# A change to a kernel

A Trainium2 kernel in raw Bass. Each change is traced through the code before it is run; then its result is given, and at the end why.

## The inputs

From the reference program:

~~~python
kernel_name = 'mk_macaron_d1_jaxref_r8_f81ab6'
~~~

The reference program's inputs, by name, type and shape:

~~~text
L0_attn_x: float32 [2, 1024, 128]
L0_attn_ln_g: float32 [2, 128]
L0_attn_ln_b: float32 [2, 128]
L0_attn_W_in: float32 [2, 256, 128]
L0_attn_b_in: float32 [2, 256]
L0_attn_W_h: float32 [2, 128, 128]
L0_attn_b_h: float32 [2, 128]
L0_attn_W_out: float32 [2, 128, 128]
L0_attn_b_out: float32 [2, 128]
L0_ffn_gate_w: float32 [8, 128]
L0_ffn_expert_gate: float32 [8, 352, 128]
L0_ffn_expert_up: float32 [8, 352, 128]
L0_ffn_expert_down: float32 [8, 128, 352]
L0_ffn_shared_gate: float32 [352, 128]
L0_ffn_shared_up: float32 [352, 128]
L0_ffn_shared_down: float32 [128, 352]
~~~

## The kernel

This version passes the check below. Parts that the changes do not touch are left out, as marked.

~~~python
from contextlib import ExitStack
import concourse.bass as bass
from concourse import mybir
F32 = mybir.dt.float32
F16 = mybir.dt.float16
U32 = mybir.dt.uint32
ALU = mybir.AluOpType
ACT = mybir.ActivationFunctionType
AX = mybir.AxisListType
P = 128
STEPS = 64
SEQS = 2
TOK = STEPS * SEQS
LAYERS = 2
EXPERTS = 8
FFNS = 1 + EXPERTS
START = 15
LAG = STEPS + 12
RING = 2 * STEPS
HALVES = 2 * STEPS
LEAD_HI, LEAD_LO = 3, 1
FIRST_SLOT = -10
BEHIND = 3
ROOM = 5.2
TAKEN = {8: 2, 10: 2.5, 11: 2, 15: 1.6, 21: 2, 23: 2.5, 24: 2, 27: 1.6, 36: 2, 39: 1.2, 43: 2, 46: 1.2}
DVE_BUSY = (13, 15, 25, 27, 39, 51)
EPS = 1e-5
GUARD = 1e-20
X_SCALE = 16.0
W_SCALE = 64.0
UNSCALE = 1.0 / (X_SCALE * W_SCALE)
H_SCALE = 16384.0
H_GRID = H_SCALE / 2048
ROUND = 1.5 * 2 ** 23 * H_GRID
SLOTS = 12
STATE = SEQS * SLOTS
COPIES = 4
C_STEP = 7
HI, LO = 5, 11
GATE, GATE_STEP, INVERSE = 3, 8, 8
FACTORS = (0.0, -1.0 / H_SCALE, H_SCALE / 2, 0.0, 1.0, 1.0, -1.0, 2.0 / H_SCALE, 0.0, -H_SCALE, -0.5, 0.0)
Z_SCALE = H_SCALE * W_SCALE
GATE_FLOOR = -1.0 + 2.0 ** -24
PIECES = 8
AT_IN1 = dict(stats_x=1, moments_x=2, y=10, gate0=26, gate1=27,
              inverse0=28, inverse1=36, inverse2=44, inverse3=45, inverse4=58, inverse5=62,
              inverse6=66, inverse7=69,
              rstd_x=3, rstd_y=4, biased=12, saved=40,
              turned=17, project_v=21, project_b=21, project_u=23, normed=14, affine=18, gate_tanh=24)
# ... lines 50 to 53 left out
AT_JOIN = dict(read_out=55, x=55)
AT_FFN = dict(
# ... lines 56 to 58 left out
           turned=87, logits=93, high=88, full=89, logits_copied=96),
    b=dict(stats=56, moments=57, normed=70, low=79, top_logit=83, total=93, inv_total=94,
           top_probs=98, top_index=100, inv_pair=107,
           rstd=58, exps=84, probs=95, pair=99, mix=108,
           turned=73, logits=79, high=74, full=75, logits_copied=82))
IN1 = dict(
    dve=["stats_x", "moments_x", "y", "gate0", "gate1", *(f"inverse{n}" for n in range(PIECES))],
    pool=["eps_x", "rstd_x", "var_y", "eps_y", "rstd_y", "biased", "saved"],
    pe=["turned", "projected"],
    act=["normed", "affine", "gate_tanh"])
IN2 = dict(
    dve=["y", "stats_y", "moments_y", "normed", "gate0", "inverse0", "gate1",
         *(f"inverse{n}" for n in range(1, PIECES))],
    pool=["biased", "eps_y", "rstd_y"],
    pe=["read_out", "turned", "projected"],
    act=["affine", "gate_tanh"])
JOIN = dict(dve=["x"], pool=[], pe=["read_out"], act=[])
FFN_IN = dict(
    dve=["stats", "moments", "normed", "top_logit", "total", "inv_total", "top_probs",
         "top_index", "inv_pair"],
    pool=["eps", "rstd", "shifted", "exps", "probs", "pair", "guarded", "weights", "index_f",
          "first", "second", "mix"],
    pe=["turned", "logits"],
    act=["high", "full", "logits_copied"])
class Window:
    def __init__(self, n):
        self.static = n
    def parity(self, d):
        return (self.static + d) % 2
    def tile(self, d):
        return self.static + d
    def active(self, d, tiles):
        return 0 <= self.static + d < tiles
    def count(self, per, d, c, layer=0):
        return max(per * (self.static + d) + c, 0)
class Stage:
    def __init__(self, steps, sems):
        self.steps, self.sem = steps, sems
    def past(self, win, eng, step, d):
        steps = self.steps[eng]
        return win.count(len(steps), d, steps.index(step) + 1)
def macaron(nc, x, ln_g, ln_b, w_in, b_in, b_vh, b_h_row, w_h, w_out, b_out, gate_w, expert_gate,
            expert_up, expert_down, shared_gate, shared_up, shared_down, out):
    T = x.shape[1]
    TILES = T // STEPS
    F = shared_down.shape[0]
    CHUNKS = -(-F // P)
    CH = [min(P, F - c * P) for c in range(CHUNKS)]
    JOBS = FFNS * CHUNKS
    FIRST, LAST = -2, TILES + 2
    with ExitStack() as ctx:
        def sb(name, shape, dt=F32):
            return ctx.enter_context(nc.sbuf_tensor(name, shape, dt))
        def sem(name):
            return ctx.enter_context(nc.semaphore(name))
# ... lines 114 to 136 left out
        x0 = [sb(f"x0_{q}", [TOK, P]) for q in range(2)]
        acc_a = [sb(f"acc_a{q}", [TOK, P]) for q in range(2)]
        x1 = [sb(f"x1_{q}", [TOK, P]) for q in range(2)]
        x2 = [sb(f"x2_{q}", [TOK, P]) for q in range(2)]
# ... lines 141 to 148 left out
        y1 = sb("y1", [TOK, P])
        hist = sb("hist", [P, (RING - LAG + 2 * (RING + RING - LAG) + STEPS) * STATE], F16)
        coef = [[sb(f"coef{l}{q}", [P, TOK, SLOTS]) for q in range(2)] for l in range(LAYERS)]
# ... lines 152 to 154 left out
        u_tanh = [sb(f"u_tanh{l}", [P, TOK]) for l in range(LAYERS)]
        xn = [sb(f"xn{l}", [TOK, P]) for l in range(LAYERS)]
        xaT = [sb(f"xaT{l}", [P, TOK]) for l in range(LAYERS)]
        st = {s: sb(f"st_{s}", [TOK, 6]) for s in ("x", "y0", "y1", "fa", "fb")}
        mv = {s: sb(f"mv_{s}", [TOK, 2]) for s in ("x", "y0", "y1", "fa", "fb")}
        ve = {s: sb(f"ve_{s}", [TOK, 1]) for s in ("x", "y0", "y1", "fa", "fb")}
        rs = {s: sb(f"rs_{s}", [TOK, 1]) for s in ("x", "y0", "y1", "fa", "fb")}
        fn = {h: sb(f"fn_{h}", [TOK, P]) for h in "ab"}
        fT = {h: sb(f"fT_{h}", [P, TOK]) for h in "ab"}
        rt = {h: {n: sb(f"rt_{n}_{h}", [TOK, w], U32 if n == "index" else F32)
                  for n, w in dict(logits=8, top=8, shifted=8, exps=8, total=1, inv=1, probs=8,
                                   ptop=8, index=8, pair=1, guarded=1, ipair=1, weights=2,
                                   index_f=2, first=8, second=8).items()} for h in "ab"}
        zb = [[ctx.enter_context(nc.psum_tensor(f"zb{l}{q}", [P, 512], F32)) for q in range(2)]
              for l in range(LAYERS)]
        gu = [ctx.enter_context(nc.psum_tensor(f"gu{q}", [P, 2, 2 * TOK], F32)) for q in range(2)]
        dn = [ctx.enter_context(nc.psum_tensor(f"dn{q}", [P, 512], F32)) for q in range(2)]
        w_loaded = sem("w_loaded")
        gw_loaded = sem("gw_loaded")
        G_PARTS = [(0, 1)] + [(e, min(e + 2, FFNS)) for e in range(1, FFNS, 2)]
        D_PARTS = [(0, 1)] + [(e, min(e + 4, FFNS)) for e in range(1, FFNS, 4)]
# ... lines 176 to 182 left out
        POOL_CONSTS = 5 + 2 + SLOTS + 6 + 4 + BEHIND + 2
        DVE_CONSTS = 13
# ... lines 185 to 196 left out
        def stage(name, steps):
            return Stage(steps, {e: sem(f"{name}_{e}") for e, s in steps.items() if s})
        in1, in2, join = stage("in1", IN1), stage("in2", IN2), stage("join", JOIN)
        ffn_in = {h: stage(f"ffn_in_{h}", FFN_IN) for h in "ab"}
        block = ctx.enter_context(nc.Block())
        def windows(run, first=FIRST):
            for n in range(first, LAST + 1):
                run(Window(n))
        def rnn_slot(win, k):
            g = win.static * STEPS + k // 2 - START
            return g if k % 2 == 0 and 0 <= g < T + LAG else None
        def layer_step(g, l):
            n = g - l * LAG
            return divmod(n, STEPS) if 0 <= n < T else None
        def h_count(g, l):
            return min(max(g - l * LAG, 0), T)
# ... lines 213 to 244 left out
        def jobs_at(win, k, at):
            for w in range(2):
                if halves(win, w):
                    for j in range(JOBS):
                        if at[j] == k - w * HALVES:
                            yield j, w, halves(win, w)
        def products_at(win, k):
            for w in range(2):
                if halves(win, w) and k % 2 == 0:
                    for j in range(JOBS):
                        passes = [p for p in range(6) if 2 * product_slots[j][p] == k - w * HALVES]
                        for g in range(2):
                            if [p for p in passes if p // 3 == g]:
                                yield j, w, halves(win, w), g, [p % 3 for p in passes if p // 3 == g]
        def splits_at(win, k, lead):
            if win.static in (-2, -1):
                for e in range(FFNS):
                    if begin[max(e * CHUNKS - lead, 0)] == k + (win.static + 1) * HALVES:
                        yield e
        def wide(win, w, e):
            n = win.static + w
            return 0 <= n <= TILES or n == TILES + 1 and e < FFNS // 2 + 1
        def halves(win, w):
            return [(h, d) for h, d in (("a", w + 1), ("b", w - 3)) if win.active(d, TILES)]
        def span(on):
            return slice(0 if on[0][0] == "a" else TOK, 2 * TOK if on[-1][0] == "b" else TOK)
        def at_step(buf, t):
            return buf[:, SEQS * t:SEQS * (t + 1), :].rearrange("p s c -> p (s c)")
        def place(g, l):
            return (l * RING + (g - l * LAG) % RING) * STATE
        def states(g, on, slot):
            at = place(g, on[0])
            step = place(g, 1) - at if len(on) > 1 else STATE
            return hist[:, at:at + len(on) * step].rearrange("p (l x) -> p l x", l=len(on))[:, :, slot:STATE:SLOTS]\
                .unsqueeze(3).to_broadcast([P, len(on), SEQS, COPIES])
        cols = {"a": slice(0, TOK), "b": slice(TOK, 2 * TOK)}
        rows = [slice(e * F + c * P, e * F + c * P + CH[c]) for e in range(FFNS) for c in range(CHUNKS)]
        @block.sync
        def _(sp):
            def window(win):
                d = 2
                if win.active(d, TILES):
                    sp.wait_ge(acc_done["a"], win.count(FFNS, 0, 1))
                    sp.wait_ge(ffn_in["a"].sem["dve"], ffn_in["a"].past(win, "dve", "normed", d - 1))
                    for s in range(SEQS):
                        t = win.tile(d)
                        src = x[s, bass.ds(t * STEPS, STEPS), :]
                        sp.dma_start(x0[win.parity(d)][s:TOK:SEQS, :], src)\
                          .then_inc(x_loaded, 16)
                d = -3
                if win.active(d, TILES):
                    sp.wait_ge(acc_done["b"], win.count(FFNS, d, FFNS))
                    sp.wait_ge(out_stored, win.count(32, d, 0))
                    for s in range(SEQS):
                        t = win.tile(d)
                        dst = out[s, bass.ds(t * STEPS, STEPS), :]
                        sp.dma_start(dst, acc_b[win.parity(d)][s:TOK:SEQS, :])\
                          .then_inc(out_stored, 16)
            window(Window(FIRST))
            sp.dma_start(gw[:], gate_w).then_inc(gw_loaded, 16)
            wd_v = wd[:].rearrange("p (e c) d -> p e c d", c=CHUNKS)
            def load_gate_up(n):
                a, b = G_PARTS[n]
                for g, shared, routed in ((0, shared_gate, expert_gate), (1, shared_up, expert_up)):
                    src = shared if n == 0 else routed[:, (a - 1) * F:(b - 1) * F]
                    sp.dma_start(w32[g][:, a * F:b * F], src).then_inc(g_loaded[n], 16)
# ... lines 311 to 341 left out
        def _(pool):
# ... lines 343 to 351 left out
            def recurrent_consts():
                for l in range(LAYERS):
                    pool.memset(hist[:, place(l * LAG - 1, l):place(l * LAG - 1, l) + STATE], 0.0).then_inc(consts_pool, 1)
                for slot, value in enumerate(FACTORS):
                    pool.memset(factors[:, slot:slot + 1], value).then_inc(consts_pool, 1)
                for q in range(2):
                    pool.memset(feed[q][:], 0.0).then_inc(consts_pool, 1)
                pool.wait_ge(consts_pool, 5 + 2 + SLOTS + 2)
                for q in range(2):
                    for slot, value in ((4, ROUND), (5, -ROUND)):
                        pool.memset(feed[q][:, :, :, slot], value).then_inc(consts_pool, 1)
            def gate_consts(n):
                l, q = divmod(n, 2)
                pool.tensor_copy(coef[l][q][:], factors[:].unsqueeze(1).to_broadcast([P, TOK, SLOTS]))\
                    .then_inc(consts_pool, 1)
            def token_consts():
                for q in range(BEHIND):
                    pool.memset(hidden[q][:, cols["b"]], 0.0).then_inc(consts_pool, 1)
                for q in range(2):
                    pool.memset(xs[q][:, :, cols["b"]], 0.0).then_inc(consts_pool, 1)
            def rstd(win, stg, name, d, moments, suffix=""):
                pool.wait_ge(stg.sem["dve"], stg.past(win, "dve", moments, d))
                pool.tensor_scalar(ve[name][:], mv[name][:, 1:2], EPS, None, ALU.add).then_inc(stg.sem["pool"], 1)
                pool.wait_ge(stg.sem["pool"], stg.past(win, "pool", "eps" + suffix, d))
                pool.tensor_tensor(rs[name][:], ve[name][:], minus_half[:], ALU.pow).then_inc(stg.sem["pool"], 1)
            def route(win, h, k, d, q):
                stg, r, at = ffn_in[h], rt[h], AT_FFN[h]
                if k == at["rstd"]:
                    rstd(win, stg, "f" + h, d, "moments")
                if k == at["exps"]:
                    pool.wait_ge(stg.sem["dve"], stg.past(win, "dve", "top_logit", d))
                    pool.tensor_scalar(r["shifted"][:], r["logits"][:], r["top"][:, 0:1], None,
                                       ALU.subtract).then_inc(stg.sem["pool"], 1)
                    pool.wait_ge(stg.sem["pool"], stg.past(win, "pool", "shifted", d))
                    pool.tensor_tensor(r["exps"][:], euler[:], r["shifted"][:], ALU.pow).then_inc(stg.sem["pool"], 1)
                if k == at["probs"]:
                    pool.wait_ge(stg.sem["dve"], stg.past(win, "dve", "inv_total", d))
                    pool.tensor_scalar(r["probs"][:], r["exps"][:], r["inv"][:], None, ALU.mult).then_inc(stg.sem["pool"], 1)
                if k == at["pair"]:
                    pool.wait_ge(stg.sem["dve"], stg.past(win, "dve", "top_probs", d))
                    pool.tensor_tensor(r["pair"][:], r["ptop"][:, 0:1], r["ptop"][:, 1:2], ALU.add).then_inc(stg.sem["pool"], 1)
                    pool.wait_ge(stg.sem["pool"], stg.past(win, "pool", "pair", d))
                    pool.tensor_scalar(r["guarded"][:], r["pair"][:], GUARD, None, ALU.add).then_inc(stg.sem["pool"], 1)
                if k == at["mix"]:
                    pool.wait_ge(stg.sem["dve"], stg.past(win, "dve", "inv_pair", d))
                    pool.tensor_scalar(r["weights"][:], r["ptop"][:, 0:2], r["ipair"][:], 0.5,
                                       ALU.mult, ALU.mult).then_inc(stg.sem["pool"], 1)
                    pool.tensor_copy(r["index_f"][:], r["index"][:, 0:2]).then_inc(stg.sem["pool"], 1)
                    pool.wait_ge(stg.sem["pool"], stg.past(win, "pool", "index_f", d))
                    for n, name in enumerate(("first", "second")):
                        pool.tensor_scalar(r[name][:], experts[:], r["index_f"][:, n:n + 1],
                                           r["weights"][:, n:n + 1], ALU.is_equal, ALU.mult).then_inc(stg.sem["pool"], 1)
                    pool.wait_ge(stg.sem["pool"], stg.past(win, "pool", "second", d))
                    pool.tensor_tensor(comb[h][q][:], r["first"][:], r["second"][:], ALU.add).then_inc(stg.sem["pool"], 1)
            def in_1(win, k, d):
                at = AT_IN1
                if k == at["rstd_x"]:
                    rstd(win, in1, "x", d, "moments_x", "_x")
                if k == at["rstd_y"]:
                    pool.wait_ge(in1.sem["pool"], in1.past(win, "pool", "rstd_x", d))
                    pool.tensor_scalar(mv["y0"][:, 1:2], mv["x"][:, 1:2], rs["x"][:, 0:1], rs["x"][:, 0:1],
                                       ALU.mult, ALU.mult).then_inc(in1.sem["pool"], 1)
                    pool.wait_ge(in1.sem["pool"], in1.past(win, "pool", "var_y", d))
                    pool.tensor_scalar(ve["y0"][:], mv["y0"][:, 1:2], EPS, None, ALU.add).then_inc(in1.sem["pool"], 1)
                    pool.wait_ge(in1.sem["pool"], in1.past(win, "pool", "eps_y", d))
                    pool.tensor_tensor(rs["y0"][:], ve["y0"][:], minus_half[:], ALU.pow).then_inc(in1.sem["pool"], 1)
                if k == at["biased"]:
                    pool.wait_ge(in1.sem["dve"], in1.past(win, "dve", "y", d))
                    pool.tensor_tensor(y0b[win.parity(d)][:], y0[:], bo[:, 0, :], ALU.add).then_inc(in1.sem["pool"], 1)
                if k == at["saved"]:
                    pool.wait_ge(in2.sem["pool"], in2.past(win, "pool", "biased", d - 2))
                    pool.tensor_tensor(x1[win.parity(d)][:], acc_a[win.parity(d)][:], bo[:, 1, :], ALU.add)\
                        .then_inc(in1.sem["pool"], 1)
            def in_2(win, k, d):
                at = AT_IN2
                if k == at["biased"]:
                    pool.wait_ge(in2.sem["dve"], in2.past(win, "dve", "y", d))
                    pool.wait_ge(in1.sem["pool"], in1.past(win, "pool", "saved", d))
                    pool.wait_ge(join.sem["dve"], join.past(win, "dve", "x", d - 2))
                    pool.tensor_tensor(y1b[win.parity(d)][:], y1[:], x1[win.parity(d)][:], ALU.add).then_inc(in2.sem["pool"], 1)
                if k == at["rstd_y"]:
                    rstd(win, in2, "y1", d, "moments_y", "_y")
            def window(win):
                for k in range(HALVES):
                    if win.static == -1:
                        if k == 0:
                            pool.wait_ge(w_loaded, 16 * 12)
                            recurrent_consts()
                        if k in (24, 40, 56, 72):
                            gate_consts((24, 40, 56, 72).index(k))
                        if k == 88:
                            token_consts()
                    if win.active(0, TILES):
                        in_1(win, k, 0)
                    if win.active(-1, TILES):
                        in_2(win, k, -1)
                    for h, d in (("b", -2), ("a", 2)):
                        if win.active(d, TILES):
                            route(win, h, k, d, win.parity(1))
            windows(window)
        @block.scalar
        def _(act):
            def split_high(e):
                for n, (a, b) in enumerate(G_PARTS):
                    if e == a:
                        act.wait_ge(g_loaded[n], 32)
                for g in range(2):
                    act.activation(w_hi[g][:, e * F:(e + 1) * F], w32[g][:, e * F:(e + 1) * F],
                                   ACT.Copy, scale=W_SCALE).then_inc(hi_made, 1)
            def recurrent_high():
                act.wait_ge(w_loaded, 16 * 12)
                act.activation(wh16[0][:], wh[:], ACT.Copy, scale=W_SCALE).then_inc(rnn_hi, 1)
                act.activation(wo16[0][:], wo[:], ACT.Copy, scale=W_SCALE).then_inc(rnn_hi, 1)
            def drive_in(win, stg, at, l, k, d):
                q = win.parity(d)
                if l == 0 and k == at["normed"]:
                    act.wait_ge(stg.sem["dve"], stg.past(win, "dve", "y", d))
                    act.wait_ge(stg.sem["pool"], stg.past(win, "pool", "rstd_y", d))
                    act.activation(xn[0][:], y0[:], ACT.Copy, scale=rs["y0"][:, 0:1]).then_inc(stg.sem["act"], 1)
                if k == at["affine"]:
                    act.wait_ge(stg.sem["pe"], stg.past(win, "pe", "turned", d))
                    act.activation(xaT[l][:], zb[l][q][:, 3 * TOK:4 * TOK], ACT.Identity,
                                       scale=lng[:, l:l + 1], bias=lnb[:, l:l + 1]).then_inc(stg.sem["act"], 1)
                if k == at["gate_tanh"]:
                    act.wait_ge(stg.sem["pe"], stg.past(win, "pe", "projected", d))
                    act.activation(u_tanh[l][:], zb[l][q][:, TOK:2 * TOK], ACT.Tanh, scale=0.5,
                                       bias=half_bu[:, l:l + 1]).then_inc(stg.sem["act"], 1)
            def ffn_input(win, h, k, d, bank):
                stg, at = ffn_in[h], AT_FFN[h]
                if k == at["high"]:
                    act.wait_ge(stg.sem["pe"], stg.past(win, "pe", "turned", d))
                    act.activation(xs[win.parity(1)][:, 0, cols[h]], bank[:, 3 * TOK:4 * TOK],
                                       ACT.Copy, scale=X_SCALE).then_inc(stg.sem["act"], 1)
                if k == at["full"]:
                    act.activation(fT[h][:], bank[:, 3 * TOK:4 * TOK], ACT.Copy).then_inc(stg.sem["act"], 1)
                if k == at["logits_copied"]:
                    act.wait_ge(stg.sem["pe"], stg.past(win, "pe", "logits", d))
                    act.activation(rt[h]["logits"][:], bank[:, 2 * TOK:2 * TOK + EXPERTS],
                                       ACT.Copy).then_inc(stg.sem["act"], 1)
            def window(win):
                if win.static == 0:
                    act.wait_ge(consts_dve, DVE_CONSTS)
                for k in range(HALVES):
                    for e in splits_at(win, k, LEAD_HI):
                        split_high(e)
                    if win.static == -1 and k == HALVES - 20:
                        recurrent_high()
                    g = rnn_slot(win, k)
                    for l in range(LAYERS):
                        if g is not None and layer_step(g, l):
                            d, t = layer_step(g, l)
                            act.wait_ge(z_ready[l], h_count(g, l) + 1)
                            z = zb[l][d % 2][:, SEQS * t:SEQS * (t + 1)]
                            c_slots = feed[g % 2][:, l, :, 1:C_STEP + 2:C_STEP]
                            act.activation(c_slots,
                                           z.unsqueeze(2).to_broadcast([P, SEQS, 2]), ACT.Tanh,
                                           scale=1.0 / Z_SCALE).then_inc(c_ready[l], 1)
                    for j, w, on in jobs_at(win, k, silu_at):
                        n, c = CH[j % CHUNKS], span(on)
                        act.wait_ge(gu_ready, win.count(JOBS, w + 1, j + 1))
                        act.activation(silu[win.parity(w + j)][0:n, c], gu[win.parity(w + j)][0:n, 0, c], ACT.Silu,
                                       scale=UNSCALE).then_inc(silu_ready, 1)
                    if win.active(0, TILES):
                        drive_in(win, in1, AT_IN1, 0, k, 0)
                    if win.active(-1, TILES):
                        drive_in(win, in2, AT_IN2, 1, k, -1)
                    if win.active(-2, TILES):
                        ffn_input(win, "b", k, -2, zb[1][win.parity(-2)])
                    if win.active(2, TILES):
                        ffn_input(win, "a", k, 2, zb[0][win.parity(1)])
            windows(window)
        @block.vector
        def _(dve):
            dve.memset(ones[:], Z_SCALE / W_SCALE).then_inc(consts_dve, 1)
            def biases():
# ... lines 527 to 540 left out
                for n in (1, 2):
                    dve.wait_ge(consts_dve, 7 + n)
                    dve.scalar_tensor_tensor(out=bias_rows[n][:], in0=bias_part[n][:], scalar=ident[:, n:n + 1],
                                             in1=bias_rows[n - 1][:], op0=ALU.mult, op1=ALU.add).then_inc(consts_dve, 1)
                dve.tensor_scalar(wi[:, :, P:2 * P], wi[:, :, P:2 * P], Z_SCALE, None, ALU.mult)\
                   .then_inc(consts_dve, 1)
                for n, (whole, half) in enumerate(((wh, wh16), (wo, wo16))):
                    dve.wait_ge(rnn_hi, n + 1)
                    dve.scalar_tensor_tensor(out=half[1][:], in0=whole[:], scalar=W_SCALE, in1=half[0][:],
                                             op0=ALU.mult, op1=ALU.subtract).then_inc(consts_dve, 1)
            def normalise(dst, src, name):
                return dve.tensor_scalar(dst[:], src[:], mv[name][:, 0:1], rs[name][:, 0:1],
                                         ALU.subtract, ALU.mult)
            def gate(win, stg, at, l, k, d):
                q = win.parity(d)
                for n in range(2):
                    if k == at[f"gate{n}"]:
                        part = slice(n * TOK // 2, (n + 1) * TOK // 2)
                        dve.wait_ge(stg.sem["act"], stg.past(win, "act", "gate_tanh", d))
                        dve.tensor_scalar(coef[l][q][:, part, GATE::GATE_STEP],
                                          u_tanh[l][:, part].unsqueeze(2).to_broadcast([P, TOK // 2, 2]),
                                          GATE_FLOOR, 1.0, ALU.max, ALU.add).then_inc(stg.sem["dve"], 1)
                for n in range(PIECES):
                    if k == at[f"inverse{n}"]:
                        part = slice(n * TOK // PIECES, (n + 1) * TOK // PIECES)
                        dve.wait_ge(stg.sem["dve"], stg.past(win, "dve", f"gate{2 * n // PIECES}", d))
                        dve.reciprocal(coef[l][q][:, part, INVERSE], coef[l][q][:, part, GATE]).then_inc(stg.sem["dve"], 1)
            def in_1(win, k, d):
                at = AT_IN1
                if k == at["stats_x"]:
                    dve.wait_ge(acc_done["a"], win.count(FFNS, d, FFNS))
                    dve.bn_stats(st["x"][:], acc_a[win.parity(d)][:]).then_inc(in1.sem["dve"], 1)
                if k == at["moments_x"]:
                    dve.wait_ge(in1.sem["dve"], in1.past(win, "dve", "stats_x", d))
                    dve.bn_aggr(mv["x"][:], st["x"][:]).then_inc(in1.sem["dve"], 1)
                if k == at["y"]:
                    dve.wait_ge(in1.sem["pool"], in1.past(win, "pool", "rstd_x", d))
                    normalise(y0, acc_a[win.parity(d)], "x").then_inc(in1.sem["dve"], 1)
                gate(win, in1, at, 0, k, d)
            def in_2(win, k, d):
                at = AT_IN2
                if k == at["y"]:
                    dve.wait_ge(in2.sem["pe"], in2.past(win, "pe", "read_out", d))
                    dve.wait_ge(in1.sem["pool"], in1.past(win, "pool", "biased", d))
                    dve.scalar_tensor_tensor(out=y1[:], in0=zb[1][win.parity(d)][:, 2 * TOK:3 * TOK],
                                             scalar=1.0 / Z_SCALE, in1=y0b[win.parity(d)][:],
                                             op0=ALU.mult, op1=ALU.add).then_inc(in2.sem["dve"], 1)
                if k == at["stats_y"]:
                    dve.wait_ge(in2.sem["dve"], in2.past(win, "dve", "y", d))
                    dve.bn_stats(st["y1"][:], y1[:]).then_inc(in2.sem["dve"], 1)
                if k == at["moments_y"]:
                    dve.wait_ge(in2.sem["dve"], in2.past(win, "dve", "stats_y", d))
                    dve.bn_aggr(mv["y1"][:], st["y1"][:]).then_inc(in2.sem["dve"], 1)
                if k == at["normed"]:
                    dve.wait_ge(in2.sem["pool"], in2.past(win, "pool", "rstd_y", d))
                    normalise(xn[1], y1, "y1").then_inc(in2.sem["dve"], 1)
                gate(win, in2, at, 1, k, d)
            def join_x(win, k, d):
                if k == AT_JOIN["x"]:
                    dve.wait_ge(join.sem["pe"], join.past(win, "pe", "read_out", d))
                    dve.wait_ge(in2.sem["pool"], in2.past(win, "pool", "biased", d))
                    dve.scalar_tensor_tensor(out=x2[win.parity(d)][:], in0=zb[1][win.parity(d)][:, 2 * TOK:3 * TOK],
                                             scalar=1.0 / Z_SCALE, in1=y1b[win.parity(d)][:],
                                             op0=ALU.mult, op1=ALU.add).then_inc(join.sem["dve"], 1)
            def ffn_input(win, h, k, d):
                stg, r, name, at = ffn_in[h], rt[h], "f" + h, AT_FFN[h]
                src = (x0 if h == "a" else x2)[win.parity(d)]
                if k == at["stats"]:
                    if h == "a":
                        dve.wait_ge(x_loaded, win.count(32, d, 32))
                    else:
                        dve.wait_ge(join.sem["dve"], join.past(win, "dve", "x", d))
                    dve.bn_stats(st[name][:], src[:]).then_inc(stg.sem["dve"], 1)
                if k == at["moments"]:
                    dve.wait_ge(stg.sem["dve"], stg.past(win, "dve", "stats", d))
                    dve.bn_aggr(mv[name][:], st[name][:]).then_inc(stg.sem["dve"], 1)
                if k == at["normed"]:
                    dve.wait_ge(stg.sem["pool"], stg.past(win, "pool", "rstd", d))
                    normalise(fn[h], src, name).then_inc(stg.sem["dve"], 1)
                if k == at["low"]:
                    dve.wait_ge(stg.sem["act"], stg.past(win, "act", "full", d))
                    dve.scalar_tensor_tensor(
                        out=xs[win.parity(1)][:, 1, cols[h]], in0=fT[h][:], scalar=X_SCALE,
                        in1=xs[win.parity(1)][:, 0, cols[h]], op0=ALU.mult, op1=ALU.subtract).then_inc(xs_low[h], 1)
                if k == at["top_logit"]:
                    dve.wait_ge(stg.sem["act"], stg.past(win, "act", "logits_copied", d))
                    dve.max(r["top"][:], r["logits"][:]).then_inc(stg.sem["dve"], 1)
                if k == at["total"]:
                    dve.wait_ge(stg.sem["pool"], stg.past(win, "pool", "exps", d))
                    dve.tensor_reduce(r["total"][:], r["exps"][:], AX.X, ALU.add).then_inc(stg.sem["dve"], 1)
                if k == at["inv_total"]:
                    dve.wait_ge(stg.sem["dve"], stg.past(win, "dve", "total", d))
                    dve.reciprocal(r["inv"][:], r["total"][:]).then_inc(stg.sem["dve"], 1)
                if k == at["top_probs"]:
                    dve.wait_ge(stg.sem["pool"], stg.past(win, "pool", "probs", d))
                    dve.max(r["ptop"][:], r["probs"][:]).then_inc(stg.sem["dve"], 1)
                if k == at["top_index"]:
                    dve.wait_ge(stg.sem["dve"], stg.past(win, "dve", "top_probs", d))
                    dve.max_index(r["index"][:], r["ptop"][:], r["probs"][:]).then_inc(stg.sem["dve"], 1)
                if k == at["inv_pair"]:
                    dve.wait_ge(stg.sem["pool"], stg.past(win, "pool", "guarded", d))
                    dve.reciprocal(r["ipair"][:], r["guarded"][:]).then_inc(stg.sem["dve"], 1)
            def split_low(e):
                for g in range(2):
                    dve.wait_ge(hi_made, 2 * e + g + 1)
                    part = slice(e * F, (e + 1) * F)
                    dve.scalar_tensor_tensor(out=w_lo[g][:, part], in0=w32[g][:, part],
                                             scalar=W_SCALE, in1=w_hi[g][:, part], op0=ALU.mult,
                                             op1=ALU.subtract).then_inc(lo_made, 1)
            def multiply(win, h, w, j):
                n, c = CH[j % CHUNKS], cols[h]
                if h == halves(win, w)[0][0]:
                    dve.wait_ge(silu_ready, win.count(JOBS, w + 1, j + 1))
                dve.scalar_tensor_tensor(out=hidden[j % BEHIND][0:n, c], in0=gu[win.parity(w + j)][0:n, 1, c],
                                         scalar=UNSCALE, in1=silu[win.parity(w + j)][0:n, c], op0=ALU.mult,
                                         op1=ALU.mult).then_inc(hid_ready[h], 1)
            def gather(win, h, w, d, e):
# ... lines 658 to 669 left out
                dve.scalar_tensor_tensor(out=acc[:], in0=dn[win.parity(w + e)][:, cols[h]], scalar=weight,
                                         in1=so_far[:], op0=ALU.mult, op1=ALU.add).then_inc(acc_done[h], 1)
            def window(win):
                for k in range(HALVES):
                    for e in splits_at(win, k, LEAD_LO):
                        split_low(e)
                    if win.static == -1 and k == HALVES - 20:
                        biases()
                    g = rnn_slot(win, k)
                    for l in range(LAYERS):
                        if g is not None and layer_step(g, l):
                            d, t = layer_step(g, l)
                            stg = (in1, in2)[l]
                            dve.wait_ge(c_ready[l], h_count(g, l) + 1)
                            if t == 0:
                                dve.wait_ge(stg.sem["dve"], stg.past(Window(d), "dve", "gate0", 0))
                            if t % (STEPS // PIECES) == 0:
                                piece = f"inverse{t // (STEPS // PIECES)}"
                                dve.wait_ge(stg.sem["dve"], stg.past(Window(d), "dve", piece, 0))
                            if g and l == 0 or g >= T:
                                dve.wait_ge(fed, g)
                            dve.tensor_tensor_scan(
                                out=hist[:, place(g, l):place(g, l) + STATE],
                                data0=at_step(coef[l][d % 2], t),
                                data1=feed[g % 2][:, l].rearrange("p s c -> p (s c)"),
                                initial=0.0, op0=ALU.mult, op1=ALU.add).then_inc(h_ready[l], 1)
                    for h in "ab":
                        for j, w, on in jobs_at(win, k, gather_at[h]):
                            for hh, d in on:
                                if hh == h:
                                    gather(win, h, w, d, j // CHUNKS)
                    for h in "ab":
                        for j, w, on in jobs_at(win, k, multiply_at[h]):
                            for hh, d in on:
                                if hh == h:
                                    multiply(win, h, w, j)
                    if win.active(0, TILES):
                        in_1(win, k, 0)
                    if win.active(-1, TILES):
                        in_2(win, k, -1)
                    if win.active(-2, TILES):
                        join_x(win, k, -2)
                        ffn_input(win, "b", k, -2)
                    if win.active(2, TILES):
                        ffn_input(win, "a", k, 2)
                    if g is not None:
                        on = [l for l in range(LAYERS) if layer_step(g + 1, l)]
                        for l in on:
                            if layer_step(g, l):
                                dve.wait_ge(h_ready[l], h_count(g, l) + 1)
                        if on:
                            h_slots = feed[(g + 1) % 2][:, on[0]:on[-1] + 1, :, 0:SLOTS:SLOTS // COPIES]
                            dve.tensor_tensor(h_slots, states(g, on, HI), states(g, on, LO), ALU.add)\
                               .then_inc(fed, 1)
            windows(window)
        @block.tensor
        def _(pe):
            pe.wait_ge(consts_pool, 5)
            def project(win, stg, at, l, k, d):
                bank = zb[l][win.parity(d)]
                if k == at["turned"]:
                    if l == 0 and win.active(d + 1, TILES):
                        pe.wait_ge(ffn_in["a"].sem["act"], ffn_in["a"].past(win, "act", "logits_copied", d + 1))
                    by = "act" if l == 0 else "dve"
                    pe.wait_ge(stg.sem[by], stg.past(win, by, "normed", d))
                    pe.transpose(bank[:, 3 * TOK:4 * TOK], xn[l][:], ident[:]).then_inc(stg.sem["pe"], 1)
                if k == at["project_v"]:
                    pe.wait_ge(stg.sem["act"], stg.past(win, "act", "affine", d))
                    pe.matmul(bank[:, 0:TOK], wi[:, l, P:2 * P], xaT[l][:], start=True, stop=False,
                              skip_group_check=True)
                if k == at["project_b"]:
# ... lines 741 to 745 left out
            def read_out(win, stg, at, l, k, d):
                if k == at["read_out"]:
                    q = win.parity(d)
                    if l == 0:
                        pe.wait_ge(ffn_in["b"].sem["act"], ffn_in["b"].past(win, "act", "logits_copied", d - 2))
                    pe.wait_ge(h_ready[l], win.count(STEPS, d, STEPS, l))
                    first = place(win.tile(d) * STEPS + l * LAG, l)
                    for n, (slot, w) in enumerate(((HI, 0), (HI, 1), (LO, 0))):
                        mm = pe.matmul(zb[1][q][:, 2 * TOK:3 * TOK], hist[:, first + slot:first + STEPS * STATE:SLOTS],
                                       wo16[w][:, l, :], start=(n == 0), stop=(n == 2), skip_group_check=True)
                    mm.then_inc(stg.sem["pe"], 1)
            def ffn_input(win, h, k, d, bank):
                stg, at = ffn_in[h], AT_FFN[h]
                if k == at["turned"]:
                    pe.wait_ge(stg.sem["dve"], stg.past(win, "dve", "normed", d))
                    pe.transpose(bank[:, 3 * TOK:4 * TOK], fn[h][:], ident[:]).then_inc(stg.sem["pe"], 1)
                if k == at["logits"]:
                    pe.wait_ge(stg.sem["act"], stg.past(win, "act", "full", d))
                    if win.static == FIRST:
                        pe.wait_ge(gw_loaded, 16)
                    pe.matmul(bank[:, 2 * TOK:2 * TOK + EXPERTS], fT[h][:], gw[:], start=True,
                                  stop=True, skip_group_check=True).then_inc(stg.sem["pe"], 1)
            def last_of(win, w, early):
                pairs = (("a", w + 1), ("b", w - 3))
                return [(h, d) for h, d in pairs
                        if win.active(d, TILES) or (early and win.static + d == TILES)]
# ... lines 772 to 815 left out
            def window(win):
                for k in range(HALVES):
                    if win.static == -1 and k == HALVES - 20:
                        pe.wait_ge(w_loaded, 16 * 12)
                        pe.wait_ge(consts_dve, DVE_CONSTS)
                        pe.wait_ge(consts_pool, POOL_CONSTS)
                    g = rnn_slot(win, k)
                    for l in range(LAYERS):
                        if g is not None and layer_step(g, l):
                            d, t = layer_step(g, l)
                            if t == 0:
                                stg = (in1, in2)[l]
                                pe.wait_ge(stg.sem["act"], stg.past(Window(d), "act", "gate_tanh", 0))
                            if g - l * LAG:
                                pe.wait_ge(h_ready[l], h_count(g, l))
                            z = zb[l][d % 2][:, SEQS * t:SEQS * (t + 1)]
                            for n, (slot, w) in enumerate(((HI, 0), (HI, 1), (LO, 0))):
                                mm = pe.matmul(z, wh16[w][:, l, :], hist[:, place(g - 1, l) + slot:place(g - 1, l) + STATE:SLOTS],
                                               start=False, stop=(n == 2), skip_group_check=True)
                            mm.then_inc(z_ready[l], 1)
                    for j, w, on, branch, passes in products_at(win, k):
                        gate_or_up(win, on, w, j, branch, passes)
                    for h in "ab":
                        for j, w, on in jobs_at(win, k, down_at[h]):
                            down(win, on, w, j, h)
                    if win.active(0, TILES):
                        project(win, in1, AT_IN1, 0, k, 0)
                    if win.active(-1, TILES):
                        read_out(win, in2, AT_IN2, 0, k, -1)
                        project(win, in2, AT_IN2, 1, k, -1)
                    if win.active(-2, TILES):
                        read_out(win, join, AT_JOIN, 1, k, -2)
                        ffn_input(win, "b", k, -2, zb[1][win.parity(-2)])
                    if win.active(2, TILES):
                        ffn_input(win, "a", k, 2, zb[0][win.parity(1)])
            windows(window)
def kernel(**inputs):
# ... lines 853 to 857 left out
    D = b_in.shape[1] // 2
    def turned(w):
        return w.transpose(2, 0, 1).reshape(w.shape[2], -1)
# ... lines 861 to 874 left out
    for name, v in arrays.items():
        maps[name] = np.ascontiguousarray(v)
        args.append(nc.dram_tensor(name, v.shape, mybir.dt.from_np(v.dtype), kind="ExternalInput").ap())
    args.append(nc.dram_tensor("out", a["L0_attn_x"].shape, F32, kind="ExternalOutput").ap())
# ... lines 879 to 882 left out
~~~

## The check

Each version is built for the chip and then run in the instruction-level simulator with its race detector on. The run must end, and the outputs must be finite and agree with the reference within bounds. A version can fail by a data race, a semaphore race, a deadlock, NaN or inf, wrong values, a read of memory that it has not written, or a refusal by the build. The simulator fills memory that was never written with NaN and refuses most reads of bytes that still belong to an earlier tile. The race detector takes semaphore waits and drains, with what follows from them, as order. Queue order serves between TensorE's matmuls and transposes, except in the row-tile case below; on another engine it does not order a compute instruction's write after an earlier compute instruction's read, whatever the distance. It also counts as data races, when nothing orders them, two engines on one PSUM bank and 32-partition quadrant, reads included; two matmuls from different row tiles of one tiling mode into one bank and quadrant; and two Pool instructions in which different Q7 cores both read or both write the same 16 partitions, the cores being counted from each operand's start partition. A wait on an engine's compute instruction covers its earlier compute instructions. Most reads of SBUF or PSUM bytes last written under another tensor's name are refused, padding included.

## Change 1, to the kernel above

~~~diff
--- before.py
+++ after.py
@@ -40,7 +40,7 @@
 GATE, GATE_STEP, INVERSE = 3, 8, 8
 FACTORS = (0.0, -1.0 / H_SCALE, H_SCALE / 2, 0.0, 1.0, 1.0, -1.0, 2.0 / H_SCALE, 0.0, -H_SCALE, -0.5, 0.0)
 Z_SCALE = H_SCALE * W_SCALE
-GATE_FLOOR = -1.0 + 2.0 ** -24
+GATE_GUARD = 1.0 - 2.0 ** -23
 PIECES = 8
 AT_IN1 = dict(stats_x=1, moments_x=2, y=10, gate0=26, gate1=27,
               inverse0=28, inverse1=36, inverse2=44, inverse3=45, inverse4=58, inverse5=62,
@@ -62,24 +62,23 @@
            rstd=58, exps=84, probs=95, pair=99, mix=108,
            turned=73, logits=79, high=74, full=75, logits_copied=82))
 IN1 = dict(
-    dve=["stats_x", "moments_x", "y", "gate0", "gate1", *(f"inverse{n}" for n in range(PIECES))],
+    dve=["stats_x", "moments_x", "y", *(f"inverse{n}" for n in range(PIECES))],
     pool=["eps_x", "rstd_x", "var_y", "eps_y", "rstd_y", "biased", "saved"],
     pe=["turned", "projected"],
-    act=["normed", "affine", "gate_tanh"])
+    act=["normed", "affine", "gate_tanh", "gate0", "gate1"])
 IN2 = dict(
-    dve=["y", "stats_y", "moments_y", "normed", "gate0", "inverse0", "gate1",
-         *(f"inverse{n}" for n in range(1, PIECES))],
-    pool=["biased", "eps_y", "rstd_y"],
+    dve=["y", "stats_y", "moments_y", *(f"inverse{n}" for n in range(PIECES))],
+    pool=["biased", "eps_y", "rstd_y", "shift"],
     pe=["read_out", "turned", "projected"],
-    act=["affine", "gate_tanh"])
+    act=["normed", "affine", "gate_tanh", "gate0", "gate1"])
 JOIN = dict(dve=["x"], pool=[], pe=["read_out"], act=[])
 FFN_IN = dict(
-    dve=["stats", "moments", "normed", "top_logit", "total", "inv_total", "top_probs",
+    dve=["stats", "moments", "top_logit", "total", "inv_total", "top_probs",
          "top_index", "inv_pair"],
-    pool=["eps", "rstd", "shifted", "exps", "probs", "pair", "guarded", "weights", "index_f",
+    pool=["eps", "rstd", "shift", "shifted", "exps", "probs", "pair", "guarded", "weights", "index_f",
           "first", "second", "mix"],
     pe=["turned", "logits"],
-    act=["high", "full", "logits_copied"])
+    act=["normed", "high", "full", "logits_copied"])
 class Window:
     def __init__(self, n):
         self.static = n
@@ -159,6 +158,7 @@
         mv = {s: sb(f"mv_{s}", [TOK, 2]) for s in ("x", "y0", "y1", "fa", "fb")}
         ve = {s: sb(f"ve_{s}", [TOK, 1]) for s in ("x", "y0", "y1", "fa", "fb")}
         rs = {s: sb(f"rs_{s}", [TOK, 1]) for s in ("x", "y0", "y1", "fa", "fb")}
+        sh = {s: sb(f"sh_{s}", [TOK, 1]) for s in ("y1", "fa", "fb")}
         fn = {h: sb(f"fn_{h}", [TOK, P]) for h in "ab"}
         fT = {h: sb(f"fT_{h}", [P, TOK]) for h in "ab"}
         rt = {h: {n: sb(f"rt_{n}_{h}", [TOK, w], U32 if n == "index" else F32)
@@ -285,7 +285,7 @@
                 d = 2
                 if win.active(d, TILES):
                     sp.wait_ge(acc_done["a"], win.count(FFNS, 0, 1))
-                    sp.wait_ge(ffn_in["a"].sem["dve"], ffn_in["a"].past(win, "dve", "normed", d - 1))
+                    sp.wait_ge(ffn_in["a"].sem["act"], ffn_in["a"].past(win, "act", "normed", d - 1))
                     for s in range(SEQS):
                         t = win.tile(d)
                         src = x[s, bass.ds(t * STEPS, STEPS), :]
@@ -374,10 +374,15 @@
                 pool.tensor_scalar(ve[name][:], mv[name][:, 1:2], EPS, None, ALU.add).then_inc(stg.sem["pool"], 1)
                 pool.wait_ge(stg.sem["pool"], stg.past(win, "pool", "eps" + suffix, d))
                 pool.tensor_tensor(rs[name][:], ve[name][:], minus_half[:], ALU.pow).then_inc(stg.sem["pool"], 1)
+            def shift(win, stg, name, d, suffix=""):
+                pool.wait_ge(stg.sem["pool"], stg.past(win, "pool", "rstd" + suffix, d))
+                pool.tensor_scalar(sh[name][:], mv[name][:, 0:1], rs[name][:, 0:1], -1.0, ALU.mult, ALU.mult)\
+                    .then_inc(stg.sem["pool"], 1)
             def route(win, h, k, d, q):
                 stg, r, at = ffn_in[h], rt[h], AT_FFN[h]
                 if k == at["rstd"]:
                     rstd(win, stg, "f" + h, d, "moments")
+                    shift(win, stg, "f" + h, d)
                 if k == at["exps"]:
                     pool.wait_ge(stg.sem["dve"], stg.past(win, "dve", "top_logit", d))
                     pool.tensor_scalar(r["shifted"][:], r["logits"][:], r["top"][:, 0:1], None,
@@ -431,6 +436,7 @@
                     pool.tensor_tensor(y1b[win.parity(d)][:], y1[:], x1[win.parity(d)][:], ALU.add).then_inc(in2.sem["pool"], 1)
                 if k == at["rstd_y"]:
                     rstd(win, in2, "y1", d, "moments_y", "_y")
+                    shift(win, in2, "y1", d, "_y")
             def window(win):
                 for k in range(HALVES):
                     if win.static == -1:
@@ -468,6 +474,10 @@
                     act.wait_ge(stg.sem["dve"], stg.past(win, "dve", "y", d))
                     act.wait_ge(stg.sem["pool"], stg.past(win, "pool", "rstd_y", d))
                     act.activation(xn[0][:], y0[:], ACT.Copy, scale=rs["y0"][:, 0:1]).then_inc(stg.sem["act"], 1)
+                if l == 1 and k == at["normed"]:
+                    act.wait_ge(stg.sem["pool"], stg.past(win, "pool", "shift", d))
+                    act.activation(xn[1][:], y1[:], ACT.Identity, scale=rs["y1"][:, 0:1], bias=sh["y1"][:, 0:1])\
+                       .then_inc(stg.sem["act"], 1)
                 if k == at["affine"]:
                     act.wait_ge(stg.sem["pe"], stg.past(win, "pe", "turned", d))
                     act.activation(xaT[l][:], zb[l][q][:, 3 * TOK:4 * TOK], ACT.Identity,
@@ -476,8 +486,20 @@
                     act.wait_ge(stg.sem["pe"], stg.past(win, "pe", "projected", d))
                     act.activation(u_tanh[l][:], zb[l][q][:, TOK:2 * TOK], ACT.Tanh, scale=0.5,
                                        bias=half_bu[:, l:l + 1]).then_inc(stg.sem["act"], 1)
+                for n in range(2):
+                    if k == at[f"gate{n}"]:
+                        part = slice(n * TOK // 2, (n + 1) * TOK // 2)
+                        act.wait_ge(stg.sem["act"], stg.past(win, "act", "gate_tanh", d))
+                        act.activation(coef[l][q][:, part, GATE::GATE_STEP],
+                                       u_tanh[l][:, part].unsqueeze(2).to_broadcast([P, TOK // 2, 2]),
+                                       ACT.Copy, scale=GATE_GUARD, bias=1.0).then_inc(stg.sem["act"], 1)
             def ffn_input(win, h, k, d, bank):
                 stg, at = ffn_in[h], AT_FFN[h]
+                if k == at["normed"]:
+                    src = (x0 if h == "a" else x2)[win.parity(d)]
+                    act.wait_ge(stg.sem["pool"], stg.past(win, "pool", "shift", d))
+                    act.activation(fn[h][:], src[:], ACT.Identity, scale=rs["f" + h][:, 0:1], bias=sh["f" + h][:, 0:1])\
+                       .then_inc(stg.sem["act"], 1)
                 if k == at["high"]:
                     act.wait_ge(stg.sem["pe"], stg.past(win, "pe", "turned", d))
                     act.activation(xs[win.parity(1)][:, 0, cols[h]], bank[:, 3 * TOK:4 * TOK],
@@ -553,17 +575,10 @@
                                          ALU.subtract, ALU.mult)
             def gate(win, stg, at, l, k, d):
                 q = win.parity(d)
-                for n in range(2):
-                    if k == at[f"gate{n}"]:
-                        part = slice(n * TOK // 2, (n + 1) * TOK // 2)
-                        dve.wait_ge(stg.sem["act"], stg.past(win, "act", "gate_tanh", d))
-                        dve.tensor_scalar(coef[l][q][:, part, GATE::GATE_STEP],
-                                          u_tanh[l][:, part].unsqueeze(2).to_broadcast([P, TOK // 2, 2]),
-                                          GATE_FLOOR, 1.0, ALU.max, ALU.add).then_inc(stg.sem["dve"], 1)
                 for n in range(PIECES):
                     if k == at[f"inverse{n}"]:
                         part = slice(n * TOK // PIECES, (n + 1) * TOK // PIECES)
-                        dve.wait_ge(stg.sem["dve"], stg.past(win, "dve", f"gate{2 * n // PIECES}", d))
+                        dve.wait_ge(stg.sem["act"], stg.past(win, "act", f"gate{2 * n // PIECES}", d))
                         dve.reciprocal(coef[l][q][:, part, INVERSE], coef[l][q][:, part, GATE]).then_inc(stg.sem["dve"], 1)
             def in_1(win, k, d):
                 at = AT_IN1
@@ -591,9 +606,6 @@
                 if k == at["moments_y"]:
                     dve.wait_ge(in2.sem["dve"], in2.past(win, "dve", "stats_y", d))
                     dve.bn_aggr(mv["y1"][:], st["y1"][:]).then_inc(in2.sem["dve"], 1)
-                if k == at["normed"]:
-                    dve.wait_ge(in2.sem["pool"], in2.past(win, "pool", "rstd_y", d))
-                    normalise(xn[1], y1, "y1").then_inc(in2.sem["dve"], 1)
                 gate(win, in2, at, 1, k, d)
             def join_x(win, k, d):
                 if k == AT_JOIN["x"]:
@@ -614,9 +626,6 @@
                 if k == at["moments"]:
                     dve.wait_ge(stg.sem["dve"], stg.past(win, "dve", "stats", d))
                     dve.bn_aggr(mv[name][:], st[name][:]).then_inc(stg.sem["dve"], 1)
-                if k == at["normed"]:
-                    dve.wait_ge(stg.sem["pool"], stg.past(win, "pool", "rstd", d))
-                    normalise(fn[h], src, name).then_inc(stg.sem["dve"], 1)
                 if k == at["low"]:
                     dve.wait_ge(stg.sem["act"], stg.past(win, "act", "full", d))
                     dve.scalar_tensor_tensor(
@@ -682,7 +691,7 @@
                             stg = (in1, in2)[l]
                             dve.wait_ge(c_ready[l], h_count(g, l) + 1)
                             if t == 0:
-                                dve.wait_ge(stg.sem["dve"], stg.past(Window(d), "dve", "gate0", 0))
+                                dve.wait_ge(stg.sem["act"], stg.past(Window(d), "act", "gate0", 0))
                             if t % (STEPS // PIECES) == 0:
                                 piece = f"inverse{t // (STEPS // PIECES)}"
                                 dve.wait_ge(stg.sem["dve"], stg.past(Window(d), "dve", piece, 0))
@@ -730,8 +739,7 @@
                 if k == at["turned"]:
                     if l == 0 and win.active(d + 1, TILES):
                         pe.wait_ge(ffn_in["a"].sem["act"], ffn_in["a"].past(win, "act", "logits_copied", d + 1))
-                    by = "act" if l == 0 else "dve"
-                    pe.wait_ge(stg.sem[by], stg.past(win, by, "normed", d))
+                    pe.wait_ge(stg.sem["act"], stg.past(win, "act", "normed", d))
                     pe.transpose(bank[:, 3 * TOK:4 * TOK], xn[l][:], ident[:]).then_inc(stg.sem["pe"], 1)
                 if k == at["project_v"]:
                     pe.wait_ge(stg.sem["act"], stg.past(win, "act", "affine", d))
@@ -757,7 +765,7 @@
             def ffn_input(win, h, k, d, bank):
                 stg, at = ffn_in[h], AT_FFN[h]
                 if k == at["turned"]:
-                    pe.wait_ge(stg.sem["dve"], stg.past(win, "dve", "normed", d))
+                    pe.wait_ge(stg.sem["act"], stg.past(win, "act", "normed", d))
                     pe.transpose(bank[:, 3 * TOK:4 * TOK], fn[h][:], ident[:]).then_inc(stg.sem["pe"], 1)
                 if k == at["logits"]:
                     pe.wait_ge(stg.sem["act"], stg.past(win, "act", "full", d))
~~~

### Trace

1. The diff, hunk by hunk.
- `GATE_FLOOR` becomes `GATE_GUARD = 1.0 - 2.0 ** -23`.
- IN1: `gate0`, `gate1` go from dve to act (dve 11, act 5).
- IN2: dve loses `normed` and the gates, pool gains `shift` (4), act becomes normed, affine, gate_tanh, gate0, gate1 (5).
- FFN_IN: dve loses `normed`, pool gains `shift`, act gains `normed` (4).
- New SBUF `sh` [TOK,1] for y1, fa, fb.
- Sync: the x0 reload waits on act `normed`.
- Pool: `shift` writes -mean*rstd after each `rstd` of ffn and in2.
- Scalar: writes xn[1], fn[h] and the gate slots of coef.
- Vector: the same writes are removed; `inverse` and the t == 0 scan wait on act gates.
- Tensor: `turned` waits on act `normed`.

2. Do the increments follow the lists? in1 on act: slots 14, 18, 24, 26, 27, matching normed, affine, gate_tanh, gate0, gate1. Ffn b: normed 70, high 74, full 75, logits_copied 82. Pool ffn: eps, rstd, shift at slot 58, then shifted at 84. For in2 the slots are left out, but the old vector list has normed before gate0 and gate0 before gate1, and the waits need affine and gate_tanh between them. Each semaphore has one incrementing engine. Counts: in1 gate0 of tile 0 is 4, tile 1 is 9, tile m is 5m+4, for both `win` and `Window(d)`. Consistent.

3. Operand legality. `act.activation(coef..., ACT.Copy, scale=GATE_GUARD, bias=1.0)` has immediates, output [P,64,2] from slots 3 and 11, and an input broadcast to the same shape. The Trainium skill page on ScalarE gives out = func(scale*in + bias), with immediates or [P,1] pointers, so Copy with 1.0 is legal. Identity with two [TOK,1] pointers resembles `affine`. Pool's tensor_scalar takes one AP and one immediate, as `weights` does. All operands are SBUF. Space grows by three tiny columns.

4. Values. At tanh = -1 the gate is 1 - (1 - 2^-23) = 2^-23, positive, and its reciprocal is 2^23, finite. At tanh = 1 it is 2 - 2^-23, representable. The absolute change is at most about 1.2e-7. x*rs - mean*rs against (x-mean)*rs differs by rounding only, as means are not huge. No NaN arises.

5. Does act write coef before pool's constants or while old scans read it? Tile 0: gate0 waits gate_tanh, which waits pe `projected`; PE waited `consts_pool` at POOL_CONSTS in window -1. Tile m, layer 0: at window m, k = 26, g = 64m-2, and act has waited z_ready for that step; PE's matmul waited `h_ready[l], h_count(g, l)`, which covers scans of tile m-2 (done by g = 64(m-1)-1). Layer 1's scans of tile m-2 end at window m, k = 54, and its gate is in window m+1. Ordered.

6. Do scans see the gates? Tokens 0..63 are steps 0..31, behind inverse0..3, which wait gate0. Step 32 waits inverse4, and `f"gate{2 * n // PIECES}"` gives gate1 for n = 4..7. The last step, 63, belongs to inverse7, again gate1. Closed for all pieces.

7. u_tanh is now read and rewritten by one engine, where queue order does not order a write after a read. Does act's gate_tanh for m+1 follow gate1's read for m? DVE waited gate1 at inverse4, then issued scan t = 32 with `then_inc(h_ready[l], 1)`; PE waits h_ready, and act waits `z_ready[l]` for the following steps, all before the next gate_tanh. That round trip holds for both layers. The read after gate_tanh has its own wait on `gate_tanh`.

8. y1, rs, sh and mv of in2. Act's normed waits pool `shift`, which follows rstd and `moments_y`, so y1, rs and sh are written. The next `y` on DVE must follow act's read and pool's `biased` read: DVE waited act gate0 of tile m at inverse0, which has behind it normed, shift and biased. Pool's next rstd follows `biased`, which waits DVE `y` of m+1, issued after that same wait. moments_y of m+1 overwrites mv after shift by the same chain. Ordered.

9. xn[1] and fn are now written by act and read by PE. Act waited pe `turned` for `affine` and `high` of the previous tile. Ordered.

10. Ffn: rs, sh, mv. Pool's next rstd comes after its wait on `top_logit`, behind which are logits_copied and normed. DVE's next moments comes after `total` waited `exps`, later on Pool than shift. The removed DVE waits on pool rstd leave nothing open in mv or st.

11. x0 and x2. SP in window n waits act normed of tile n+1: 4(n+1)+1. n = -1 gives 1, tile 0's normed of window -2. This covers act's read of tile n; the DVE stats are covered through shift and moments, and the first accumulation through acc_done. x2 is rewritten two tiles later by DVE, which waited act `full` of tile m. RAW for x0 passes through `x_loaded`, stats, moments, shift.

12. Which orders did PE's wait on DVE normed supply? It covered join x's read of zb[1] and DVE `low` of the previous tile (read of fT before the next `full`). Now PE waits act normed, then shift, then DVE moments, which is after `x` (55 against 57) and after the previous window's low. logits: act waits shift of m+1, after pool's `shifted` of m. For in2, DVE's PSUM read `y` precedes moments_y. Bank sharing stays ordered; act's new instructions touch no PSUM.

13. Other orders from the removed DVE waits on Pool. y0 is rewritten at k = 10 after `rstd_x` of m+1, later on Pool than `biased` of m. mv_x is rewritten after gate0 of m, behind which act waited `rstd_y`, covering var_y. acc_a of tile m+2 is first written late in window m or after, once DVE waited `exps` of that tile, past `saved` at 40. ptop, index and ipair keep their own waits.

14. A cycle? In window m, DVE at 28 waits act's 26; act's earlier tanh steps need z from PE and h from DVE scans at lower slots. Act at 70 waits pool's 58, which waits DVE's 57. In2's gate0 slot precedes inverse0. No cycle shows.

15. gather, down, gate_or_up and biases are wholly or partly left out; nothing printed in them uses a removed name.

16. Weighing: no fault found. The riskiest new access is the act rewrite of u_tanh after its own gate1 read, closed by `dve.wait_ge(stg.sem["act"], ... gate{2 * n // PIECES})` with h_ready and z_ready. The coef write by act is next, closed by z_ready. The forecast is a pass, with residual risk in the hidden lines and in rounding.

Verdict before the run: it passes the check (chance of passing: 85 in 100).

### Result

The version passed the check.

## Why change 1 passed

A near version failed with a data race:

~~~text
RaceCondition: Single-core race (core 0)
READ(u_tanh0) without proper synchronization with prior op WRITE(u_tanh0) which is Activation instruction #67, but this READ is only synchronized with Activation instructions through #65.
Prior Instruction I-1526 : ACT Activation wait:S[in1_pe]>=2 out=[dt.float32@u_tanh0_set:[[128, 128], [1, 128]]] in=[dt.float32@zb00_set+128:[[512, 128], [1, 128]], dt.float32@half_bu_set:[[2, 128], [1, 1]], 0.5, 0] func=ActivationFunctionType.Tanh  update:S[in1_act]++1
[cut]
~~~

From that version to this one:

~~~diff
--- before.py
+++ after.py
@@ -490,4 +490,5 @@
                     if k == at[f"gate{n}"]:
                         part = slice(n * TOK // 2, (n + 1) * TOK // 2)
+                        act.wait_ge(stg.sem["act"], stg.past(win, "act", "gate_tanh", d))
                         act.activation(coef[l][q][:, part, GATE::GATE_STEP],
                                        u_tanh[l][:, part].unsqueeze(2).to_broadcast([P, TOK // 2, 2]),
~~~

The place most likely to break is where the gate conversion moves onto the engine that makes its input. In the passing kernel the Vector engine read `u_tanh`, and `dve.wait_ge(stg.sem["act"], stg.past(win, "act", "gate_tanh", d))` ordered that read. Now the Scalar engine writes `u_tanh` with Tanh and reads it back for `coef`. The block keeps the wait in its new form, `act.wait_ge(stg.sem["act"], stg.past(win, "act", "gate_tanh", d))`, before each half. For tile 0 of `in1` the value is 3, reached by the third increment in the list normed, affine, gate_tanh.

The near version lacks only that line. Its message names the pair's write, I-1526, a Tanh activation that waits for `in1_pe` at 2 and updates `in1_act`. The READ of `u_tanh0` was synchronized with Activation instructions only through #65, while the write is #67. The read's own entry is cut, so it is likely the `gate0` activation. The message supplies the rule: program order on the Scalar engine does not make a write visible to a later read.

The Trainium skill on VectorE measures stale same-engine reads, a ScalarE accumulator output used as the next `scale` among them. It does not measure this full-tile case, and neither version was run on a chip.

The waits of `inverse` and of the t == 0 scan moved to the `act` semaphore along with the producer.

The trace in hindsight. The forecast was right. Step 7 decided it: "The read after gate_tanh has its own wait on `gate_tanh`" is the order whose loss the near run reports. Step 16 then ranks the later overwrite of `u_tanh` as riskiest, though the near run exposes the read after the write.

Step 5 is false in "end at window m, k = 54". The last layer 1 step of tile m-2 is g = 64(m-1) - 1 + 76 = 64m + 11, so k = 2(11 + 15) = 52. The conclusion stands, since that gate runs in window m+1.

Step 13 on `acc_a` rests on `gather`, partly left out, and on unprinted slots. The result settles in the simulator the doubts on rounding, cycles and left-out lines for this check, not on a chip.

To carry over. When an operation moves onto the engine that produces its input, check that a wait that covers the producer, or a drain, stands before the read. On the Scalar engine the race detector does not take issue order as making the write visible.
